# Reordering the vector engine's scan and finish stages across batches, with the weight-product scratch moved into the weight staging tile

A Trainium2 kernel in raw Bass, reviewed for correctness before it was run.

## The reference

~~~python
import numpy as np
import jax
import jax.numpy as jnp
def _softmax(x, axis=-1):
    return jax.nn.softmax(x, axis=axis)
def _gelu(x):
    return jax.nn.gelu(x, approximate=True)
def _silu(x):
    return jax.nn.silu(x)
def _sigmoid(x):
    return jax.nn.sigmoid(x)
def _layernorm(x, axis=-1, eps=1e-5):
    m = jnp.mean(x, axis=axis, keepdims=True)
    v = jnp.var(x, axis=axis, keepdims=True)
    return (x - m) / jnp.sqrt(v + eps)
def _scatter_add(tgt, idx, src, axis=0):
    return tgt.at[idx].add(src)
def _segment_sum(src, seg, n):
    return jax.ops.segment_sum(src, seg, n)
kernel_name = 'mk_rec_standalone_d1_rec_5a872a'
def setup_inputs(seed: int = 0):
    np.random.seed(seed)
    _w = jnp.asarray
    def _rec_inputs():
        import jax
        import jax.numpy as jnp
        _rk = jax.random.key(seed)
        r_inputs = -7.10856e-05 + 0.999911 * jax.random.normal(jax.random.fold_in(_rk, 1), (16384, 4096), jnp.float32)
        return r_inputs
    r_inputs = _rec_inputs()
    def _L0_rec_setup():
        import jax, jax.numpy as jnp
        import numpy as np
        B, D, L = (16384, 4096, 6)
        key = jax.random.key(seed)
        k_x, k_w = jax.random.split(key)
        inputs = jax.random.normal(k_x, (B, D), dtype=jnp.float32)
        bound = float(np.sqrt(6.0 / (D + 1)))
        w = jax.random.uniform(k_w, (L, D, 1), dtype=jnp.float32, minval=-bound, maxval=bound)
        b = jnp.zeros((L, D), dtype=jnp.float32)
        return {'inputs': inputs, 'w': w, 'b': b}
    _L0_rec_all = _L0_rec_setup()
    _L0_rec_in = {k: v for k, v in _L0_rec_all.items() if k in ('w', 'b', )}
    del _L0_rec_all
    return {
        "r_inputs": r_inputs,
        "L0_rec_w": _L0_rec_in["w"],
        "L0_rec_b": _L0_rec_in["b"],
    }
def reference(r_inputs, L0_rec_w, L0_rec_b):
    import jax
    import jax.numpy as jnp
    def _L0_rec_ref(inputs, w, b):
        import jax, jax.numpy as jnp
        import numpy as np
        B, D, L = (16384, 4096, 6)
        x0 = inputs
        def step(x, wb):
            wi, bi = wb
            xw = jnp.matmul(x, wi)
            x_new = x0 * xw + bi + x
            return (x_new, None)
        x, _ = jax.lax.scan(step, inputs, (w, b))
        return x
    y = _L0_rec_ref(r_inputs, L0_rec_w, L0_rec_b)
    return y
_drawn_inputs = setup_inputs
def setup_inputs(seed=0):
    import zlib
    import numpy as np
    out = dict(_drawn_inputs(seed))
    spreads = {'L0_rec_b': (0.0, 0.1)}
    factors = {}
    for name, (base, spread) in spreads.items():
        noise = np.random.default_rng([zlib.crc32(name.encode()), seed]).standard_normal(out[name].shape)
        drawn = base * np.exp(spread * noise) if base else spread * noise
        out[name] = jnp.asarray(drawn.astype(out[name].dtype))
    for name, factor in factors.items():
        out[name] = (out[name] * factor).astype(out[name].dtype)
    return out
~~~

## The kernel before

This version passed the check below.

~~~python
from contextlib import ExitStack
import concourse.bass as bass
from concourse import mybir
F32 = mybir.dt.float32
ALU = mybir.AluOpType
ACT = mybir.ActivationFunctionType
P = 128
Q = 32
G = P // Q
TB = 2
BR = 4
KM = 2
NCHUNK = 4
LP = 8
BANK = 512
HALF_BANKS = 4
def cross_network(nc, x, w, b, out):
    rows, D = x.shape
    L = w.shape[0]
    n_tiles = rows // P
    n_batches = n_tiles // TB
    n_slots = BR * TB
    n_rounds = n_batches // BR
    CH = D // NCHUNK
    KB = CH // Q
    HALF = HALF_BANKS * BANK
    n_halves = D // HALF
    assert L <= LP and G * LP == Q and n_tiles % n_slots == 0 and D % HALF == 0 and CH % (Q * G) == 0
    w_rows = w.rearrange("l d a -> l (d a)")
    with ExitStack() as ctx:
        def sb(name, shape):
            return ctx.enter_context(nc.sbuf_tensor(name, shape, F32))
        def ps(name, shape):
            return ctx.enter_context(nc.psum_tensor(name, shape, F32))
        def sem(name):
            return ctx.enter_context(nc.semaphore(name))
        tiles = sb("tiles", [P, n_slots, D])
        blocks = sb("blocks", [P, NCHUNK, TB, CH])
        weights = sb("weights", [P, D // Q, Q])
        c_last = sb("c_last", [P, D])
        ones = sb("ones", [P, P])
        earlier = sb("earlier", [L, LP])
        ident = sb("ident", [L, LP])
        group_mask = sb("group_mask", [P, G])
        lanes = sb("lanes", [P, P // LP])
        layer_sel = sb("layer_sel", [P, KM, LP])
        cw_part = sb("cw_part", [L, n_halves])
        cw_sum = sb("cw_sum", [L, 1])
        cw_diag = sb("cw_diag", [L, LP])
        cw = sb("cw", [P, LP])
        spread = sb("spread", [P, TB, KM, G, Q])
        growth = sb("growth", [P, TB, LP])
        scale = sb("scale", [P, 2, TB, LP])
        w_stage = tiles[:, n_slots - 1, :]
        b_stage = tiles[0:L, n_slots - 2, :]
        cw_prod = tiles[0:L, n_slots - 3, :]
        dots = ps("dots", [P, TB, KM, Q])
        turned = ps("turned", [P, TB, LP])
        scratch = ps("scratch", [P, HALF])
        x_landed = [sem(f"x_landed{s}") for s in range(n_slots)]
        y_stored = [sem(f"y_stored{s}") for s in range(n_slots)]
        w_landed = [sem(f"w_landed{g}") for g in range(G)]
        b_landed = sem("b_landed")
        stage_zeroed = sem("stage_zeroed")
        ones_ready = sem("ones_ready")
        zeros_ready = sem("zeros_ready")
        masks_built = sem("masks_built")
        weights_ready = sem("weights_ready")
        group_mask_ready = sem("group_mask_ready")
        scratch_filled = sem("scratch_filled")
        products_summed = sem("products_summed")
        cw_summed = sem("cw_summed")
        cw_diag_ready = sem("cw_diag_ready")
        scratch_copied = sem("scratch_copied")
        blocks_ready = sem("blocks_ready")
        blocks_used = sem("blocks_used")
        dots_spread = sem("dots_spread")
        turned_ready = sem("turned_ready")
        growth_ready = sem("growth_ready")
        scale_ready = sem("scale_ready")
        tiles_done = sem("tiles_done")
        block = ctx.enter_context(nc.Block())
        @block.sync
        def _(sp):
            sp.dma_start(b_stage, b).then_inc(b_landed, 16)
            sp.dma_start(tiles[:, 0, :], x[0:P, :]).then_inc(x_landed[0], 16)
            sp.wait_ge(stage_zeroed, 2)
            for g in range(G):
                at = g * Q + g * LP
                sp.dma_start(w_stage[at:at + L, :], w_rows).then_inc(w_landed[g], 16)
            for s in range(1, n_slots):
                if s == n_slots - 3:
                    sp.wait_ge(products_summed, n_halves)
                    sp.wait_ge(weights_ready, 1)
                sp.dma_start(tiles[:, s, :], x[s * P:(s + 1) * P, :]).then_inc(x_landed[s], 16)
            with sp.Fori(1, n_rounds) as r:
                for s in range(n_slots):
                    sp.wait_ge(y_stored[s], r * 16)
                    sp.dma_start(tiles[:, s, :], x[bass.ds((r * n_slots + s) * P, P), :]).then_inc(x_landed[s], 16)
        @block.gpsimd
        def _(pool):
            nc.gpsimd.memset(w_stage[:, 0:D // 2], 0.0).then_inc(stage_zeroed, 1)
            nc.gpsimd.memset(layer_sel[:], 0.0).then_inc(zeros_ready, 1)
            nc.gpsimd.memset(ident[:], 0.0).then_inc(zeros_ready, 1)
            pool.wait_ge(ones_ready, 1)
            nc.gpsimd.affine_select(out=earlier[:], in_=ones[0:L, 0:LP], compare_op=ALU.is_ge, fill=0.0,
                                    base=-1, pattern=[[1, LP]], channel_multiplier=-1).then_inc(masks_built, 1)
            pool.wait_ge(zeros_ready, 2)
            nc.gpsimd.affine_select(out=ident[:], in_=ident[:], compare_op=ALU.not_equal, fill=1.0,
                                    base=0, pattern=[[-1, LP]], channel_multiplier=1).then_inc(masks_built, 1)
            for q in range(P // LP):
                m = q // G % KM
                nc.gpsimd.affine_select(out=layer_sel[:, m, :], in_=layer_sel[:, m, :],
                                        compare_op=ALU.not_equal, fill=1.0,
                                        base=-q * LP, pattern=[[-1, LP]],
                                        channel_multiplier=1).then_inc(masks_built, 1)
                pool.wait_ge(masks_built, 3 + q)
            nc.gpsimd.affine_select(out=lanes[:], in_=ones[:, 0:P // LP], compare_op=ALU.is_ge, fill=0.0,
                                    base=0, pattern=[[-LP, P // LP]],
                                    channel_multiplier=1).then_inc(masks_built, 1)
            pool.wait_ge(masks_built, 3 + P // LP)
            nc.gpsimd.affine_select(out=lanes[:], in_=lanes[:], compare_op=ALU.is_ge, fill=0.0,
                                    base=LP - 1, pattern=[[LP, P // LP]],
                                    channel_multiplier=-1).then_inc(masks_built, 1)
        @block.scalar
        def _(act):
            for h in range(n_halves):
                act.wait_ge(scratch_filled, h + 1)
                nc.scalar.copy(c_last[:, h * HALF:(h + 1) * HALF], scratch[:]).then_inc(scratch_copied, 1)
            act.wait_ge(scratch_filled, 2 * n_halves + 1)
            nc.scalar.copy(cw[:], scratch[:, 0:LP]).then_inc(scratch_copied, 1)
            def make_growth(batch, first=False):
                act.wait_ge(blocks_used, (batch + 1) * NCHUNK)
                if first:
                    act.wait_ge(group_mask_ready, 1)
                for g in range(G):
                    nc.scalar.activation(spread[:, :, :, g, :], dots[:], ACT.Copy,
                                         scale=group_mask[:, g:g + 1]).then_inc(dots_spread, 1)
                act.wait_ge(turned_ready, batch + 1)
                if not first:
                    act.wait_ge(scale_ready, batch * TB)
                nc.scalar.activation(growth[:], turned[:], ACT.Identity,
                                     bias=ones[:, 0:1]).then_inc(growth_ready, 1)
            def store(batch, round_, q):
                for t in range(TB):
                    s = q * TB + t
                    act.wait_ge(tiles_done, batch * TB + t + 1)
                    act.dma_start(out[bass.ds((round_ * n_slots + s) * P, P), :],
                                  tiles[:, s, :]).then_inc(y_stored[s], 16)
            make_growth(0, first=True)
            for q in range(1, BR):
                store(q - 1, 0, q - 1)
                make_growth(q)
            with act.Fori(1, n_rounds) as r:
                store(r * BR - 1, r - 1, BR - 1)
                make_growth(r * BR)
                for q in range(1, BR):
                    store(r * BR + q - 1, r, q - 1)
                    make_growth(r * BR + q)
            store(n_batches - 1, n_rounds - 1, BR - 1)
            for s in range(n_slots):
                act.wait_ge(y_stored[s], 16 * n_rounds)
        @block.vector
        def _(dve):
            nc.vector.memset(w_stage[:, D // 2:D], 0.0).then_inc(stage_zeroed, 1)
            nc.vector.memset(ones[:], 1.0).then_inc(ones_ready, 1)
            for g in range(G):
                dve.wait_ge(w_landed[g], 16)
            dve.wait_ge(stage_zeroed, 2)
            nc.vector.transpose(weights[:].rearrange("p k q -> p (k q)"), w_stage).then_inc(weights_ready, 1)
            for t in range(TB):
                dve.wait_ge(x_landed[t], 16)
                for c in range(NCHUNK):
                    last = nc.vector.transpose(blocks[:, c, t, :], tiles[:, t, c * CH:(c + 1) * CH])
                    if t == TB - 1:
                        last.then_inc(blocks_ready, 1)
            for h in range(n_halves):
                dve.wait_ge(scratch_filled, n_halves + h + 1)
                at = slice(h * HALF, (h + 1) * HALF)
                nc.vector.tensor_tensor_reduce(out=cw_prod[:, at], in0=scratch[0:L, :], in1=w_stage[0:L, at],
                                               scale=1.0, scalar=0.0, op0=ALU.mult, op1=ALU.add,
                                               accum_out=cw_part[:, h:h + 1]).then_inc(products_summed, 1)
            dve.wait_ge(products_summed, n_halves)
            nc.vector.reduce_sum(cw_sum[:], cw_part[:], mybir.AxisListType.X).then_inc(cw_summed, 1)
            dve.wait_ge(cw_summed, 1)
            dve.wait_ge(masks_built, 4 + P // LP)
            nc.vector.tensor_scalar(cw_diag[:], ident[:], cw_sum[:, 0:1], None, ALU.mult).then_inc(cw_diag_ready, 1)
            nc.vector.reduce_sum(group_mask[:], lanes[:].rearrange("p (i g) -> p g i", g=G),
                                 mybir.AxisListType.X).then_inc(group_mask_ready, 1)
            def transpose_chunk(batch, q, c):
                nc.vector.transpose(blocks[:, c, :, :].rearrange("p t n -> p (t n)"),
                                    tiles[:, q * TB:(q + 1) * TB, c * CH:(c + 1) * CH]
                                    ).then_inc(blocks_ready, 1)
            def scan(batch, q):
                dve.wait_ge(growth_ready, batch + 1)
                for t in range(TB):
                    nc.vector.tensor_tensor_scan(scale[:, q % 2, t, 0:L], growth[:, t, 0:L], cw[:, 0:L],
                                                 1.0, ALU.mult, ALU.add).then_inc(scale_ready, 1)
            def finish(batch, q, t):
                s = q * TB + t
                dve.wait_ge(scale_ready, batch * TB + t + 1)
                nc.vector.scalar_tensor_tensor(out=tiles[:, s, :], in0=tiles[:, s, :],
                                               scalar=scale[:, q % 2, t, L - 1:L], in1=c_last[:],
                                               op0=ALU.mult, op1=ALU.add).then_inc(tiles_done, 1)
            def transpose_and_finish(batch, q, landed):
                for s in range(q * TB, (q + 1) * TB):
                    dve.wait_ge(x_landed[s], landed)
                for c in range(NCHUNK):
                    dve.wait_ge(blocks_used, (batch - 1) * NCHUNK + c + 1)
                    transpose_chunk(batch, q, c)
                    if c == 1:
                        scan(batch - 1, (q - 1) % BR)
                    if c % 2 == 1:
                        finish(batch - 1, (q - 1) % BR, c // 2)
            dve.wait_ge(scratch_copied, n_halves + 1)
            for q in range(1, BR):
                transpose_and_finish(q, q, 16)
            with dve.Fori(1, n_rounds) as r:
                for q in range(BR):
                    transpose_and_finish(r * BR + q, q, r * 16 + 16)
            scan(n_batches - 1, BR - 1)
            for t in range(TB):
                finish(n_batches - 1, BR - 1, t)
        @block.tensor
        def _(pe):
            pe.wait_ge(b_landed, 16)
            pe.wait_ge(ones_ready, 1)
            pe.wait_ge(masks_built, 2)
            for h in range(2 * n_halves):
                if 1 <= h <= n_halves:
                    pe.wait_ge(scratch_copied, h)
                if h > n_halves:
                    pe.wait_ge(products_summed, h - n_halves)
                for c in range(HALF_BANKS):
                    at = (h % n_halves) * HALF + c * BANK
                    into = scratch[:, c * BANK:(c + 1) * BANK]
                    if h >= n_halves:
                        last = nc.tensor.matmul(into[0:L, :], earlier[:, 0:L], b_stage[:, at:at + BANK],
                                                start=True, stop=True)
                    else:
                        last = nc.tensor.matmul(into, ones[0:L, :], b_stage[:, at:at + BANK],
                                                start=True, stop=True)
                last.then_inc(scratch_filled, 1)
            pe.wait_ge(cw_diag_ready, 1)
            nc.tensor.matmul(scratch[:, 0:LP], ones[0:L, :], cw_diag[:], start=True,
                             stop=True).then_inc(scratch_filled, 1)
            pe.wait_ge(weights_ready, 1)
            parts = G // KM
            def batch_dots(batch, first=False):
                if not first:
                    pe.wait_ge(dots_spread, batch * G)
                for c in range(NCHUNK):
                    pe.wait_ge(blocks_ready, batch * NCHUNK + c + 1)
                    for k in range(0, KB, KM):
                        i = k // KM % parts
                        at = i * KM * Q
                        last = nc.tensor.matmul(dots[at:at + KM * Q, :, :, :],
                                                weights[:, c * KB + k:c * KB + k + KM, :],
                                                blocks[:, c, :, k * Q:(k + KM) * Q],
                                                start=(c == 0 and k < parts * KM),
                                                stop=(c == NCHUNK - 1 and k >= KB - parts * KM),
                                                tile_position=(0, at))
                    last.then_inc(blocks_used, 1)
                pe.wait_ge(dots_spread, batch * G + G)
                if not first:
                    pe.wait_ge(growth_ready, batch)
                else:
                    pe.wait_ge(masks_built, 4 + P // LP)
                for t in range(TB):
                    for m in range(KM):
                        last = nc.tensor.matmul(turned[:, t, :], spread[:, t, m, :, :], layer_sel[:, m, :],
                                                start=(m == 0), stop=(m == KM - 1))
                last.then_inc(turned_ready, 1)
            batch_dots(0, first=True)
            with pe.Fori(1, n_batches) as n:
                batch_dots(n)
_INS = ["r_inputs", "L0_rec_w", "L0_rec_b"]
def kernel(**inputs):
    import numpy as _np
    import concourse.bacc as _bacc
    from concourse import mybir as _mybir
    from concourse.bass_utils import run_bass_kernel_spmd as _run
    nc = _bacc.Bacc("TRN2", target_bir_lowering=False, num_devices=1)
    arrays, args = {}, []
    for name in _INS:
        a = _np.ascontiguousarray(inputs[name])
        arrays[f"in_{name}_dram"] = a
        args.append(nc.dram_tensor(f"in_{name}_dram", a.shape, _mybir.dt.from_np(a.dtype), kind="ExternalInput").ap())
    shape = tuple(arrays["in_r_inputs_dram"].shape)
    out = nc.dram_tensor("out_0_dram", shape, _mybir.dt.float32, kind="ExternalOutput").ap()
    cross_network(nc, *args, out)
    r = _run(nc, [arrays], core_ids=[0])
    return r.results[0]["out_0_dram"]
~~~

## The change

The change starts finishing a batch as soon as its scale factors exist, instead of waiting for the next batch's transposes. The vector engine transposes batch n and finishes the second tile of batch n-1 while TensorE computes batch n's `dots`. It then scans batch n and finishes its first tile, so that tile's store can leave earlier. The separate `cw_prod` scratch goes away: the products overwrite the weight rows in `w_stage`, so slot 5 can be loaded with no wait during start-up.

~~~diff
--- before.py
+++ after.py
@@ -52,9 +52,8 @@
         growth = sb("growth", [P, TB, LP])
         scale = sb("scale", [P, 2, TB, LP])
         w_stage = tiles[:, n_slots - 1, :]
         b_stage = tiles[0:L, n_slots - 2, :]
-        cw_prod = tiles[0:L, n_slots - 3, :]
         dots = ps("dots", [P, TB, KM, Q])
         turned = ps("turned", [P, TB, LP])
         scratch = ps("scratch", [P, HALF])
         x_landed = [sem(f"x_landed{s}") for s in range(n_slots)]
@@ -88,9 +87,9 @@
             for g in range(G):
                 at = g * Q + g * LP
                 sp.dma_start(w_stage[at:at + L, :], w_rows).then_inc(w_landed[g], 16)
             for s in range(1, n_slots):
-                if s == n_slots - 3:
+                if s == n_slots - 2:
                     sp.wait_ge(products_summed, n_halves)
                     sp.wait_ge(weights_ready, 1)
                 sp.dma_start(tiles[:, s, :], x[s * P:(s + 1) * P, :]).then_inc(x_landed[s], 16)
             with sp.Fori(1, n_rounds) as r:
@@ -173,12 +172,13 @@
                 for c in range(NCHUNK):
                     last = nc.vector.transpose(blocks[:, c, t, :], tiles[:, t, c * CH:(c + 1) * CH])
                     if t == TB - 1:
                         last.then_inc(blocks_ready, 1)
+            dve.wait_ge(weights_ready, 1)
             for h in range(n_halves):
                 dve.wait_ge(scratch_filled, n_halves + h + 1)
                 at = slice(h * HALF, (h + 1) * HALF)
-                nc.vector.tensor_tensor_reduce(out=cw_prod[:, at], in0=scratch[0:L, :], in1=w_stage[0:L, at],
+                nc.vector.tensor_tensor_reduce(out=w_stage[0:L, at], in0=scratch[0:L, :], in1=w_stage[0:L, at],
                                                scale=1.0, scalar=0.0, op0=ALU.mult, op1=ALU.add,
                                                accum_out=cw_part[:, h:h + 1]).then_inc(products_summed, 1)
             dve.wait_ge(products_summed, n_halves)
             nc.vector.reduce_sum(cw_sum[:], cw_part[:], mybir.AxisListType.X).then_inc(cw_summed, 1)
@@ -207,21 +207,22 @@
                     dve.wait_ge(x_landed[s], landed)
                 for c in range(NCHUNK):
                     dve.wait_ge(blocks_used, (batch - 1) * NCHUNK + c + 1)
                     transpose_chunk(batch, q, c)
-                    if c == 1:
-                        scan(batch - 1, (q - 1) % BR)
-                    if c % 2 == 1:
-                        finish(batch - 1, (q - 1) % BR, c // 2)
+                finish(batch - 1, (q - 1) % BR, TB - 1)
+                scan(batch, q)
+                for t in range(TB - 1):
+                    finish(batch, q, t)
             dve.wait_ge(scratch_copied, n_halves + 1)
+            scan(0, 0)
+            for t in range(TB - 1):
+                finish(0, 0, t)
             for q in range(1, BR):
                 transpose_and_finish(q, q, 16)
             with dve.Fori(1, n_rounds) as r:
                 for q in range(BR):
                     transpose_and_finish(r * BR + q, q, r * 16 + 16)
-            scan(n_batches - 1, BR - 1)
-            for t in range(TB):
-                finish(n_batches - 1, BR - 1, t)
+            finish(n_batches - 1, BR - 1, TB - 1)
         @block.tensor
         def _(pe):
             pe.wait_ge(b_landed, 16)
             pe.wait_ge(ones_ready, 1)
~~~

## The check

The check is the build for the chip, then a run in the instruction-level simulator with its race detector on. The run must end, and the outputs must be finite and agree with the reference within bounds. The ways it can end:

A. it passes
B. a data race: two accesses to the same memory (SBUF, PSUM or DRAM) that nothing orders, a PSUM bank conflict among them
C. a semaphore race: a wait that different increments can meet, or an increment or clear that is not ordered with a wait and can change what the wait sees
D. deadlock or hang: instructions wait on each other for ever, whether the build finds the cycle, the simulator stops, or the run times out
E. NaN or inf turns up in an output or on the way
F. wrong values: finite, but they differ from the reference by more than the check allows
G. a read of memory that was never written or still holds another tile's data, or an access out of bounds
H. the build refuses the kernel: no space, an operand or instruction that the hardware rules do not allow, or a check of the builder such as low-precision accumulation
I. the chip stops the program with an error

## The review, before the run

Sizes: 128 tiles, `TB` = 2, 64 batches, 8 slots, 16 rounds, `n_halves` = 2.

**Circular waits (highest risk).** On VectorE the order for batch b is now four transposes, `finish(b-1, TB-1)`, `scan(b)`, `finish(b, 0)`.
- `scan(b)` waits for `growth_ready` ≥ b+1, which comes from `make_growth(b)`.
- ScalarE reaches `make_growth(b)` only after `store(b-1)`, which waits for `tiles_done` ≥ 2(b-1)+2. That is `finish(b-1, 1)`, issued just before `scan(b)`, so the cycle is open. The opposite order would hang.
- `make_growth(b)` also waits for `blocks_used` ≥ 4(b+1). PE needs `blocks_ready` up to 4b+4, and all four transposes of batch b precede the scan.
- `scale_ready` ≥ 2b is met by `scan(b-1)`.
- The transposes of b wait for `blocks_used` up to 4b, from the previous batch, and for `x_landed` of their two slots. The SP reload needs batch b-4 stored. `scan(b-1)` already implies `store(b-2)` was passed.

**Ends of the pipeline.** `scan(0, 0)` and `finish(0, 0, 0)` follow `dve.wait_ge(scratch_copied, n_halves + 1)`, so `cw` and `c_last` are complete. `make_growth(0)` needs nothing later from VectorE, because `group_mask_ready` and the first `blocks_ready` come earlier. The last loop trip scans batch 63 and finishes its tile 0, and the trailing `finish(n_batches - 1, BR - 1, TB - 1)` gives `tiles_done` = 128, the final store's wait. Finishes still run (0,0), (0,1), (1,0), and so on, so `batch * TB + t + 1` names the right tile.

**In-place tile update against the transposes.** `finish(b, q, 0)` now runs in the same call that transposed the tile. The transposes raise `blocks_ready`; PE waits for all four and raises `blocks_used`; ScalarE then raises `growth_ready`, which the scan awaits. The reads are complete before the write. Batch 0 follows the same chain.

**`scale` and `growth`.** `scan(b)` writes half `q % 2`; `finish(b-1, 1)` reads the other half. The last reader of the same half, `finish(b-2, 1)`, is ordered through `tiles_done`, `store` and `growth_ready`. At q = 0 the previous index is 3, half 1, matching its scan. `growth` is rewritten only after `scale_ready` ≥ 2b.

**`w_stage` as output.** The weight transpose reads all of `w_stage`, and the added `dve.wait_ge(weights_ready, 1)` completes it before the overwrite. The two halves write disjoint columns. `out` and `in1` are the same access pattern, as `out` and `in0` already are in `finish`. This is an fp32 two-tensor operation; the Trainium skill's VectorE page gives that only the 1× mode, so the split-port overlap problem does not arise. Nothing reads the weight rows afterwards. Zeroing and the four DMAs are awaited earlier.

**Staged slot reloads.** The SP guard moves to `if s == n_slots - 2`, slot 6 (`b_stage`); slot 7 (`w_stage`) follows it. `products_summed` ≥ 2 implies `scratch_filled` ≥ 4, so every matmul reading `b_stage` is done and both product writes have landed. Slot 5 no longer holds staging data and may load early.

**Semaphore counts.** `x_landed[s]` and `y_stored[s]` rise once per round. Each reload is ordered behind its store, and that store behind VectorE's wait, so no increment runs ahead of a wait. `growth_ready`, `scale_ready` and `tiles_done` each have one incrementing engine.

**PSUM.** Matmul flags and extents are unchanged. Transposes of batch b+1 now start after `growth(b)` has read `turned`, so overlap between `dots` writes and `turned` reads only shrinks.

**Numerics and space.** The formulas are unchanged. Removing an alias costs no SBUF, and no use of `cw_prod` remains.

The place that deserves the least trust is the in-place `tensor_tensor_reduce`, should the builder or simulator object to `out` sharing bytes with `in1`. The existing in-place vector operation and the exact match of the two patterns argue against that.

Chances: A 92%, B 3%, C 1%, D 1.5%, E 0.3%, F 1%, G 0.4%, H 0.7%, I 0.1%.

Forecast: A

## The result

The version passed the check.

## An earlier try

An earlier version of this change failed with a data race:

~~~text
RaceCondition: Single-core race (core 0)
WRITE(tiles) without proper synchronization with prior op READ(tiles) which is DVE instruction #3, but this WRITE is only synchronized with DVE instructions through #2.
Prior Instruction I-477 : DVE StreamTranspose wait:S[stage_zeroed]>=2 out=[dt.float32@weights_set:[[4096, 128], [1, 4096]]] in=[dt.float32@tiles_set+28672:[[32768, 128], [1, 4096]]]  update:S[weights_ready]++1
Current Instruction I-489 : DVE TENSOR_TENSOR_REDUCE wait:S[scratch_filled]>=3 out=[dt.float32@tiles_set+28672:[[32768, 6], [1, 2048]], dt.float32@cw_part_set:[[2, 6], [1, 1]]] in=[dt.float32@scratch_set:[[2048, 6], [1, 2048]], dt.float32@tiles_set+28672:[[32768, 6], [1, 2048]], 0, 1] isa_opcode=174 verify=True op_name=TENSOR_TENSOR_REDUCE rd1_en=True subdim=0 shape=CustomDveShape.TTSS imm2=0.0 row=1 perf_max=0 stateful=False 
~~~

From that version to this one:

~~~diff
--- before.py
+++ after.py
@@ -173,6 +173,7 @@
                     last = nc.vector.transpose(blocks[:, c, t, :], tiles[:, t, c * CH:(c + 1) * CH])
                     if t == TB - 1:
                         last.then_inc(blocks_ready, 1)
+            dve.wait_ge(weights_ready, 1)
             for h in range(n_halves):
                 dve.wait_ge(scratch_filled, n_halves + h + 1)
                 at = slice(h * HALF, (h + 1) * HALF)
~~~

## Which parts matter

Each of these was run through the same check:

- the change without its part at lines 56 to 56 (from `cw_prod = tiles[0:L, n_slots - 3, :]`) of the kernel before: passed the check
- the change without its part at lines 92 to 92 (from `if s == n_slots - 3:`) of the kernel before: passed the check
- the change without its part at lines 177 to 177 (from `for h in range(n_halves):`) of the kernel before: failed with a data race ("RaceCondition: Single-core race (core 0) / WRITE(tiles) without proper synchronization with prior op READ(tiles) which is DVE instruction #3, but this WRITE is only synchronized with DVE instructions through #2. / Prior Instruction I-477 : DVE StreamTranspose wait:S[stage_zeroed]>=2 out=[dt.float32@weights_set:[[4096, 128], [1, 4096]]] in=[dt.float32@tiles_set+28672:[[32768, 128], [1, 4096]]]  update:S[weights_ready]++1")

## Why

**The in-place product write.** The runs decide this one. `tensor_tensor_reduce` now writes `out=w_stage[0:L, at]`, which is six rows of tile slot 7. The weight transpose reads all of that slot.

Both instructions sit on VectorE, in that order, but the race detector does not accept program order as a finish. The added `dve.wait_ge(weights_ready, 1)` waits for the increment that the transpose itself carries, so its read is over before the write.

The earlier try lacked that line and failed. The run without the part at line 177 of the kernel before failed with the same report.

The report's numbers follow from the code. VectorE's instructions begin with the `w_stage` memset, the `ones` memset and the weight transpose, so the transpose is #3. The reduce was "only synchronized with DVE instructions through #2". Its one wait just ahead, `scratch_filled` >= 3, leads back to TensorE, which had waited for `ones_ready` (#2). TensorE waits for `weights_ready` only after `cw_diag_ready`, which comes later than the reduces. Nothing that the reduce waited for carried the transpose's completion.

In the kernel before, the product went to `cw_prod` in slot 5, so the transpose and the reduce only read `w_stage` and needed no such wait.

**Staging slots and their reload.** SP now waits at `if s == n_slots - 2:`, before slot 6 (`b_stage`) and slot 7 (`w_stage`). `products_summed` >= 2 follows `scratch_filled` >= 4, so the four bias passes have read `b_stage` and both products are written.

The run that kept the old guard at slot 5 passed, and so did the run that kept the unused `cw_prod` name. The first edit only lets slot 5 load earlier, and the second is cleanup. A guard one slot later would let the slot 6 load overwrite `b_stage` with no wait on its TensorE readers (not run).

**Order of finish and scan.** For batch b >= 1 VectorE runs four transposes, `finish(batch - 1, (q - 1) % BR, TB - 1)`, then `scan(batch, q)`. ScalarE runs `store` of batch b-1, then `make_growth` of b. The store waits for `tiles_done` >= 2b, which that finish supplies. The scan waits for `growth_ready` >= b+1, which comes after the store.

Suppose `scan(batch, q)` stood before that finish. VectorE, at the scan, would wait for `make_growth`, which is later on ScalarE than the store. ScalarE, at the store, would wait for the finish, which is later on VectorE than the scan. Neither could move (not run).

**Overwriting a tile just transposed.** `finish(batch, q, t)` writes a tile whose transposes are in the same call. The chain is `blocks_ready` to TensorE, `blocks_used` to ScalarE, then `growth_ready` to the scan, then `scale_ready` to the finish. It closes before the write.

**The alternating `scale` halves.** `scan(b)` writes half `q % 2`, last read by `finish` of batch b-2. That finish raised `tiles_done`, which `store` of b-2 awaited before `growth_ready` reached b. `scan(b-1)` had already waited for that value.

**Not settled.** No run left out any part of the scan and finish reordering, so those chains rest on reading plus passing runs that all kept the reordering whole. Whether stores really leave earlier was not measured.

## On a chip

The pass does not show how silicon treats a `tensor_tensor_reduce` whose `out` is exactly its `in1`; no run on a chip is shown and no page states a rule for that instruction. The Trainium skill's page "VectorE: DVE Perf Modes" says the drain between Vector instructions does not fence data and measures stale same-engine read-after-write, but it does not measure the write-after-read order that the added wait protects. So whether the earlier try would have gone wrong on a chip is open too.

## The review in hindsight

The forecast was right. The step that decided it was "the added `dve.wait_ge(weights_ready, 1)` completes it before the overwrite". The earlier try and the run without that line both failed exactly there.

The slot reload and circular-wait arguments also hold. The review's order of `finish(b-1, 1)` before the scan, with "The opposite order would hang", matches the code, though no run tested the opposite.

One omission, not an error, stands beside the ranking. The least-trusted place was given as the `tensor_tensor_reduce` sharing bytes between `out` and `in1`. The pass shows that neither the builder nor the simulator objected to that. The pair that the runs show to depend on the added wait is the same instruction's write against the earlier transpose's read. The review closed that pair correctly, without saying that no other wait covers it. Tracing `scratch_filled` back to TensorE, whose `weights_ready` wait comes later, would have shown that the added line stands alone.

One small flaw: the perf-mode remark carries the page's `tensor_tensor` row over to `tensor_tensor_reduce`, which the page does not list. The PSUM operand `scratch` is the firmer ground, since the page says 2×_2P needs the source in SBUF.

## What to carry to other kernels

When a result is redirected into a buffer that the instruction only read before, list every earlier reader, those on the same engine included, and find a semaphore wait (or, for a reader on the same engine, an explicit drain) that carries each one's completion. Program order on one engine did not satisfy the race detector here. Trace the waits already in place back to what they really prove, because a wait on another engine's increment covers this engine's own earlier work only as far as that engine had waited for it, directly or through others.
